# A change to a kernel

A Trainium2 kernel in Tile for eight cores. Each change is traced through the code before it is run; then its result is given, and at the end why.

## The inputs

From the reference program:

~~~python
kernel_name = 'mk_flamingo_gated_d1_seqx_r4_9703c6'
~~~

The reference program's inputs, by name, type and shape, before any split over the cores:

~~~text
x: bfloat16 [8, 256, 512]
ctx_2048: bfloat16 [8, 256, 512]
g_xattn: bfloat16 [1]
g_ffn: bfloat16 [1]
L0_xattn_ssm_kernel: bfloat16 [32, 512]
L0_xattn_D: bfloat16 [32]
L0_ffn_W1: bfloat16 [6, 2048, 512]
L0_ffn_B1: bfloat16 [6, 2048]
L0_ffn_W2: bfloat16 [6, 512, 2048]
L0_ffn_B2: bfloat16 [6, 512]
L0_ffn_LN_G: bfloat16 [5, 512]
L0_ffn_LN_B: bfloat16 [5, 512]
~~~

## The kernel

This version passes the check below.

~~~python
from concourse import mybir
import concourse.bass as bass
from concourse.ap import AP
from concourse.masks import make_identity
BF = mybir.dt.bfloat16
F32 = mybir.dt.float32
I32 = mybir.dt.int32
ALU = mybir.AluOpType
ACT = mybir.ActivationFunctionType
ALLC = ("core_a", "core_b", "hbm")
GROUPS = [list(range(8))]
NB = 6
EPS = 1e-5
MAGIC = float(0x5F3759DF)
def input_shard_spec():
    return {
        "x": (None, ALLC, None),
        "ctx_2048": (None, ALLC, None),
        "L0_xattn_ssm_kernel": (ALLC, None),
        "L0_xattn_D": (ALLC,),
        "L0_ffn_W1": (None, "hbm", ("core_a", "core_b")),
        "L0_ffn_W2": (None, None, ALLC),
    }
def view(ap, dims, offset=0):
    return AP(tensor=ap.tensor, offset=ap.offset + offset, ap=[list(ap.ap[0])] + [list(d) for d in dims])
def kernel(tc, ins, outs):
    nc = tc.nc
    W1, W2 = ins["L0_ffn_W1"], ins["L0_ffn_W2"]
    ssm = ins["L0_xattn_ssm_kernel"]
    out = outs[0]
    def rsqrt_steps(pool, v, shape, tag, dt=F32):
        y = pool.tile(shape, F32, name="nw_y" + tag)
        a = pool.tile(shape, F32, name="nw_a" + tag)
        h = pool.tile(shape, F32, name="nw_h" + tag)
        p = pool.tile(shape, F32, name="nw_p" + tag)
        r = pool.tile(shape, dt, name="nw_r" + tag)
        c = 0.375 ** 0.5
        V = nc.vector
        return r, [
            lambda: V.tensor_scalar(y[:].bitcast(I32), v.bitcast(I32), -0.5, MAGIC, ALU.mult, ALU.add),
            lambda: V.tensor_tensor(a[:], y[:], y[:], ALU.mult),
            lambda: V.scalar_tensor_tensor(h[:], a[:], c, v, ALU.mult, ALU.mult),
            lambda: V.scalar_tensor_tensor(p[:], h[:], -10.0 / 3.0 * c, h[:], ALU.add, ALU.mult),
            lambda: V.scalar_tensor_tensor(r[:], p[:], 1.875, y[:], ALU.add, ALU.mult),
        ]
    PE, ACTE, DVE, SP = mybir.EngineType.PE, mybir.EngineType.Activation, mybir.EngineType.DVE, mybir.EngineType.SP
    with (
        tc.sbuf_pool(name="const", bufs=1) as cp,
        tc.sbuf_pool(name="wb", bufs=3) as wb,
        tc.sbuf_pool(name="stage", bufs=2) as sp,
        tc.sbuf_pool(name="act", bufs=2) as ap_,
        tc.sbuf_pool(name="small", bufs=1) as sm,
        tc.psum_pool(name="psa", bufs=4) as psa,
        tc.psum_pool(name="psb", bufs=3) as psb,
        tc.psum_pool(name="pss", bufs=1) as pss,
        tc.tile_pool(name="dram", bufs=1, space=bass.MemoryType.DRAM) as dp,
        tc.manual_schedule(engines={PE, ACTE, DVE, SP}),
    ):
        nc.scalar.preload_act_table(ACT.Gelu)
        xr = cp.tile([128, 2, 512], BF, name="xr")
        cr = cp.tile([128, 2, 512], BF, name="cr")
        xf = ins["x"][:, :, :].rearrange("b r l -> (b r) l")
        cf = ins["ctx_2048"][:, :, :].rearrange("b r l -> (b r) l")
        s4 = cp.tile([4, 640], BF, name="s4")
        d4 = cp.tile([4, 1], BF, name="d4")
        T = cp.tile([128, 4, 512], BF, name="T")
        s_ = ssm[:, :]
        gg = cp.tile([128, 2], BF, name="gg")
        nc.sync.dma_start(out=s4[:, 128:640], in_=ssm[:, :])
        nc.scalar.dma_start(out=d4[:], in_=ins["L0_xattn_D"][:].rearrange("(p o) -> p o", o=1))
        nc.sync.dma_start(out=cr[:, 0], in_=cf[0:128])
        nc.scalar.dma_start(out=cr[:, 1], in_=cf[128:256])
        nc.sync.dma_start(out=T[:, :, 128:256], in_=AP(tensor=s_.tensor, offset=s_.offset + 1, ap=[[1, 128], [512, 4], [1, 128]]))
        nc.scalar.dma_start(out=xr[:, 0], in_=xf[0:128])
        w1n, w2n = {}, {}
        def load_w1(blk, eng=nc.sync):
            w1n[blk] = sp.tile([128, 8, 128], BF, name="w1n")
            eng.dma_start(out=w1n[blk][:].rearrange("p q d -> p (q d)"), in_=W1[blk].rearrange("(p q) d -> p (q d)", p=128))
        def load_w2(blk, eng=nc.sync):
            w2n[blk] = sp.tile([128, 4, 256], BF, name="w2n")
            eng.dma_start(out=w2n[blk][:].rearrange("p q h -> p (q h)"), in_=W2[blk].rearrange("(p q) h -> p q h", p=128))
        def load_w(blk, eng=nc.sync):
            load_w1(blk, eng)
            load_w2(blk, eng)
        nc.vector.memset(s4[:, 0:128], 0.0)
        ident = cp.tile([128, 128], BF, name="ident")
        make_identity(nc, ident[:])
        onesm = cp.tile([128, 128], BF, name="onesm")
        nc.vector.memset(onesm[:], 1.0 / 512.0)
        def warm(n):
            junk = psb.tile([128, 2, 128], F32, name="pb")
            for _ in range(n):
                nc.tensor.matmul(junk[:, 0], lhsT=onesm[:], rhs=onesm[:], start=True, stop=True)
        warm(24)
        perm = cp.tile([128, 4, 12, 4], BF, name="perm")
        idv = ident[:].rearrange("p (b h r) -> p h r b", b=4, h=4)
        for h in range(4):
            nc.vector.tensor_copy(perm[:, h, 0:8], idv[:, h])
        nc.vector.tensor_copy(perm[:, :, 8:12].rearrange("p h r b -> p h (r b)"), perm[:, :, 0:4].rearrange("p h r b -> p h (r b)"))
        w1b, w2b = {}, {}
        def gather(dst, parts):
            with tc.collective(replica_groups=GROUPS, shared_outs=[dst[:]], sems=1) as cc:
                (recv,) = cc.sems
                inc = 0
                for d, s, rep, kw in parts:
                    inc += cc.remote_dma_broadcast_einops(d, s, remote_sem=recv, repeat=rep, **kw)
                cc.wait_inc(recv, inc, acquire=[dst[:]])
        def prep(blk, which):
            if which == 1:
                t = sp.tile([128, 4, 32, 8], BF, name="w1t")
                src = t[:].rearrange("p a j q -> p a (j q)")
                def step(i):
                    nc.vector.transpose(t[:, 2 * i:2 * i + 2].rearrange("p a j q -> p q a j"),
                                        w1n[blk][:].rearrange("p q (a i) -> p q a i", a=4)[:, :, 2 * i:2 * i + 2])
            else:
                t = sp.tile([128, 4, 2, 32, 4], BF, name="w2t")
                src = t[:].rearrange("p a e j q -> p a (e j q)")
                def step(i):
                    nc.vector.transpose(t[:, :, i].rearrange("p a j q -> p q a j"),
                                        w2n[blk][:].rearrange("p q (e a i) -> p e q a i", e=2, a=4)[:, i])
            return src, step
        def send(blk, which, src):
            w = (w1b, w2b)[which - 1]
            buf = w[blk] = wb.tile([128, 8, 4, 256], BF, name="wbuf")
            gather(buf, [(buf[32 * a:32 * a + 32], src[:, a, :], "R (b i) x -> S i R b x", dict(sizes=dict(b=4))) for a in range(4)])
        def send_first(srcs):
            bufs = [wb.tile([128, 8, 4, 256], BF, name="wbuf") for _ in srcs]
            w1b[0], w2b[0] = bufs
            with tc.collective(replica_groups=GROUPS, shared_outs=[b[:] for b in bufs], sems=2) as cc:
                incs = [cc.remote_dma_broadcast_einops(b[:].rearrange("p r b x -> p r (b x)"), t, remote_sem=sem, repeat="R p f -> S p R f")
                        for b, t, sem in zip(bufs, srcs, cc.sems)]
                for b, sem, inc in zip(bufs, cc.sems, incs):
                    cc.wait_inc(sem, inc, acquire=[b[:]])
        nc.vector.tensor_tensor(s4[:, 128:129], s4[:, 128:129], d4[:], ALU.add)
        for h in range(4):
            sv = s4[h:h + 1, :]
            (nc.sync if h < 2 else nc.gpsimd).dma_start(out=T[:, h, 0:128], in_=AP(tensor=sv.tensor, offset=sv.offset + 1, ap=[list(sv.ap[0]), [1, 128], [1, 128]]))
        g_ = ins["g_xattn"][:]
        nc.sync.dma_start(out=gg[:, 0:1], in_=AP(tensor=g_.tensor, offset=g_.offset, ap=[[0, 128], [1, 1]]))
        nc.sync.dma_start(out=T[:, :, 256:512], in_=AP(tensor=s_.tensor, offset=s_.offset + 129, ap=[[1, 128], [512, 4], [1, 256]]))
        load_w1(0)
        nc.sync.dma_start(out=xr[:, 1], in_=xf[128:256])
        load_w2(0)
        g_ = ins["g_ffn"][:]
        nc.sync.dma_start(out=gg[:, 1:2], in_=AP(tensor=g_.tensor, offset=g_.offset, ap=[[0, 128], [1, 1]]))
        cx = [cp.tile([128, 4, 4, 48], BF, name="cx%d" % t) for t in range(2)]
        qx = [cp.tile([128, 4, 4, 48], BF, name="qx%d" % t) for t in range(2)]
        def to_feature(src, dst, t, rev, dve=True, late=None):
            for l2 in range(2):
                ps = psa.tile([128, 2, 192], F32, name="pa")
                for i in range(2):
                    lb = 2 * l2 + i
                    s = (3 - lb) if rev else lb
                    nc.tensor.matmul(ps[:, i], lhsT=src[:, t, 128 * s:128 * s + 128], rhs=perm[:].rearrange("p h r b -> p (h r b)"),
                                     start=(i == 0), stop=True, skip_group_check=True)
                o = dst[t][:, 2 * l2:2 * l2 + 2].rearrange("p l h c -> p l (h c)")
                if late is not None:
                    late.append(lambda o=o, ps=ps: nc.scalar.copy(o, ps[:]))
                elif l2 == 0 and dve:
                    nc.vector.tensor_copy(o, ps[:])
                else:
                    nc.scalar.copy(o, ps[:])
        kv = {}
        def make_kv(eng, t, mb):
            if mb == 0:
                kv[t] = ap_.tile([128, 4, 4, 160], BF, name="kv", bufs=2)
            c0 = cx[t][:, mb, :, 0:32]
            eng.tensor_tensor(
                view(kv[t][:, mb], [[160, 4], [32, 5], [1, 32]]),
                view(c0, [[48, 4], [0, 5], [1, 32]]),
                view(c0, [[48, 4], [4, 5], [1, 32]]), ALU.mult)
        crev = cp.tile([128, 2, 512], BF, name="crev")
        for t in range(2):
            nc.vector.tensor_copy(crev[:, t], cr[:, t, ::-1])
        to_feature(crev, cx, 0, True)
        to_feature(crev, cx, 1, True, dve=False)
        warm(8)
        tg = cp.tile([128, 2], F32, name="tg")
        q = cp.tile([128, 2, 512], BF, name="q")
        def q_tasks(t):
            st_ = sm.tile([128, 6], F32, name="bst%d" % t)
            mv = sm.tile([128, 2], F32, name="mv%d" % t)
            ve = sm.tile([128, 1], F32, name="ve%d" % t)
            rsg = sm.tile([128, 1], F32, name="rsg%d" % t)
            r, steps = rsqrt_steps(sm, ve[:], [128, 1], "q%d" % t)
            return [
                lambda: nc.vector.bn_stats(st_[:], xr[:, t]),
                lambda: nc.vector.bn_aggr(mv[:], st_[:]),
                lambda: nc.vector.tensor_scalar(ve[:], mv[:, 1:2], EPS, None, ALU.add),
            ] + steps + [
                lambda: nc.vector.tensor_tensor(rsg[:], r[:], tg[:, 0:1], ALU.mult),
                lambda: nc.vector.tensor_scalar(q[:, t], xr[:, t], mv[:, 0:1], rsg[:], ALU.subtract, ALU.mult),
            ]
        firsts = []
        def w1_first():
            psw = psb.tile([128, 8, 128], BF, name="pb")
            for q_ in range(8):
                nc.tensor.transpose(psw[:, q_], w1n[0][:, q_], ident[:])
            w1x = sp.tile([128, 4, 32, 8], BF, name="w1t")
            firsts.append(w1x[:].rearrange("p b j q -> p (b j q)"))
            return lambda: nc.scalar.copy(w1x[:], psw[:].rearrange("p q (b j) -> p b j q", b=4))
        Q = q_tasks(0)
        make_kv(nc.vector, 0, 0)
        Q[0]()
        make_kv(nc.vector, 0, 1)
        for f in Q[1:8]:
            f()
        make_kv(nc.gpsimd, 0, 2)
        make_kv(nc.gpsimd, 0, 3)
        for mb in range(4):
            make_kv(nc.gpsimd, 1, mb)
        def w2_first():
            w2x = sp.tile([128, 4, 2, 32, 4], BF, name="w2t")
            for e in range(2):
                psw = psb.tile([128, 4, 128], BF, name="pb")
                for q_ in range(4):
                    nc.tensor.transpose(psw[:, q_], w2n[0][:, q_, 128 * e:128 * e + 128], ident[:])
                nc.scalar.copy(w2x[:, :, e], psw[:].rearrange("p q (k j) -> p k j q", k=4))
            firsts.append(w2x[:].rearrange("p k e j q -> p (k e j q)"))
        b1n = cp.tile([96, 128], BF, name="b1n")
        nc.sync.dma_start(out=b1n[:], in_=ins["L0_ffn_B1"][:, :].rearrange("b (g c) -> (b g) c", c=128))
        pn = cp.tile([64, 128], BF, name="pn")
        nc.sync.dma_start(out=pn[0:24], in_=ins["L0_ffn_B2"][:, :].rearrange("b (k c) -> (b k) c", c=128))
        nc.sync.dma_start(out=pn[24:44], in_=ins["L0_ffn_LN_G"][:, :].rearrange("b (k c) -> (b k) c", c=128))
        nc.sync.dma_start(out=pn[44:64], in_=ins["L0_ffn_LN_B"][:, :].rearrange("b (k c) -> (b k) c", c=128))
        load_w(1)
        def ln_state(half):
            return sm.tile([128, 2, 4, 128], BF, name="zq%d" % half)
        def ln_tasks(half, zq, blk, res):
            o = {}
            def sums():
                a = sm.tile([128, 2, 2, 128], BF, name="zs%d" % half)
                nc.vector.tensor_tensor(a[:], zq[:, :, 0:2], zq[:, :, 2:4], ALU.add)
                o["s"] = sm.tile([128, 2, 128], BF, name="zt%d" % half)
                nc.vector.tensor_tensor(o["s"][:], a[:, :, 0], a[:, :, 1], ALU.add)
            def stat1(i):
                t_ = (psb, pss)[i].tile([128, 128], F32, name=("pb", "st")[i])
                o["mean" if i == 0 else "msq"] = t_[:]
                for k in range(4):
                    nc.tensor.matmul(t_[:], lhsT=onesm[:], rhs=zq[:, i, k], start=(k == 0), stop=(k == 3))
            def stat():
                o["st"] = pss.tile([128, 2, 128], F32, name="st")
                o["mean"], o["msq"] = o["st"][:, 0], o["st"][:, 1]
                nc.tensor.matmul(o["st"][:].rearrange("p a b -> p (a b)"), lhsT=onesm[:], rhs=o["s"][:].rearrange("p a b -> p (a b)"), start=True, stop=True)
            def msq():
                o["m2"] = sm.tile([128, 128], F32, name="m2%d" % half)
                nc.scalar.activation(o["m2"][:], o["mean"], ACT.Square)
            def cent():
                o["t"] = sm.tile([128, 4, 128], BF, name="lt%d" % half)
                nc.vector.tensor_tensor(o["t"][:], zq[:, 0], o["mean"].unsqueeze(1).broadcast_to([128, 4, 128]), ALU.subtract)
            def rsq():
                v = sm.tile([128, 128], F32, name="lv%d" % half)
                nc.vector.scalar_tensor_tensor(v[:], o["msq"], EPS, o["m2"][:], ALU.add, ALU.subtract)
                o["r"], steps = rsqrt_steps(sm, v[:], [128, 128], "l%d" % half, BF)
                for f in steps:
                    f()
            def rsq_cent():
                o["t"] = sm.tile([128, 4, 128], BF, name="lt%d" % half)
                v = sm.tile([128, 128], F32, name="lv%d" % half)
                nc.vector.scalar_tensor_tensor(v[:], o["msq"], EPS, o["m2"][:], ALU.add, ALU.subtract)
                o["r"], steps = rsqrt_steps(sm, v[:], [128, 128], "l%d" % half, BF)
                for k in range(5):
                    if k < 4:
                        nc.vector.tensor_tensor(o["t"][:, k], zq[:, 0, k], o["mean"], ALU.subtract)
                    steps[k]()
            def norm():
                o["x"] = ap_.tile([128, 4, 128], BF, name="xh%d" % half)
                nc.vector.tensor_tensor(o["x"][:], o["t"][:], o["r"][:].unsqueeze(1).broadcast_to([128, 4, 128]), ALU.mult)
                if blk is None:
                    res[half] = o["x"]
                else:
                    res[half] = ap_.tile([128, 4, 128], BF, name="xo%d" % half)
            def aff():
                if blk is None:
                    return
                for k in range(4):
                    gc = PT[:, 24 + blk * 4 + k:25 + blk * 4 + k]
                    bc = PT[:, 44 + blk * 4 + k:45 + blk * 4 + k]
                    if k % 2 == 0:
                        nc.vector.tensor_scalar(res[half][:, k], o["x"][:, k], gc, bc, ALU.mult, ALU.add)
                    else:
                        nc.scalar.activation(res[half][:, k], o["x"][:, k], ACT.Identity, bias=bc, scale=gc)
            return dict(sums=sums, stat=stat, stat1=stat1, msq=msq, cent=cent, rsq=rsq, rsq_cent=rsq_cent, norm=norm, aff=aff)
        ys, att, x1, xcur, x1tok, pr = {}, {}, {}, {}, {}, {}
        first = {}
        def conv(t, lb):
            ys[t, lb] = ap_.tile([128, 4, 160], BF, name="ys", bufs=6)
            for h2 in range(2):
                y = psa.tile([128, 2, 160], F32, name="pa")
                for i in range(2):
                    for mb in range(lb + 1):
                        u = lb - mb
                        nc.tensor.matmul(y[:, i], lhsT=T[:, 2 * h2 + i, 128 * u:128 * u + 128], rhs=kv[t][:, mb, 2 * h2 + i, :],
                                         start=(i == 0 and mb == 0), stop=(mb == lb), skip_group_check=True)
                nc.scalar.copy(ys[t, lb][:, 2 * h2:2 * h2 + 2], y[:])
        def prods(t, lb, mid=()):
            p = pr[t, lb] = ap_.tile([128, 4, 256], BF, name="pr", bufs=4)
            y = ys[t, lb]
            qa = qx[t][:, lb, :, 0:32]
            if mid:
                mid[0]()
            nc.vector.tensor_tensor(view(p[:], [[256, 4], [32, 5], [1, 32]]), view(y[:], [[160, 4], [32, 5], [1, 32]]),
                                    view(qa, [[48, 4], [0, 5], [1, 32]]), ALU.mult)
            if mid:
                mid[1]()
            (nc.gpsimd if t else nc.vector).tensor_tensor(view(p[:], [[256, 4], [32, 3], [1, 32]], 160), view(y[:], [[160, 4], [32, 3], [1, 32]], 32),
                                    view(qa, [[48, 4], [4, 3], [1, 32]], 4), ALU.mult)
        def combine(t, lb):
            if t not in att:
                first[t] = lb
                att[t] = psb.tile([128, 4, 128], F32, name="pb")
            p = pr[t, lb]
            o = att[t][:, lb]
            mm = [(o, xr[:, t, 128 * lb:128 * lb + 128], perm[:, :, 0:8].rearrange("p h r b -> p h (r b)"))]
            for d in range(5):
                n = (8 - d) * 4
                mm.append((view(o, [[32, 4], [1, n]], 4 * d), ident[:], p[:, :, 32 * d:32 * d + n]))
                if d:
                    mm.append((view(o, [[32, 4], [1, 4 * d]]), ident[:], p[:, :, 32 * d + n:32 * d + 32]))
            for d in range(3):
                mm.append((o, ident[:], p[:, :, 160 + 32 * d:192 + 32 * d]))
            for i, (oo, l, r) in enumerate(mm):
                nc.tensor.matmul(oo, lhsT=l, rhs=r, start=(lb == first[t] and i == 0), stop=(i == len(mm) - 1), skip_group_check=True)
        def att_out(t):
            zq = x1[t] = cp.tile([128, 2, 4, 128], BF, name="x1_%d" % t)
            av = att[t][:].rearrange("p k (r b) -> p k r b", b=4)
            (nc.vector.tensor_copy if t else nc.scalar.copy)(zq[:, 0].rearrange("p k (b r) -> p k r b", b=4), av)
            nc.vector.tensor_tensor(zq[:, 1], zq[:, 0], zq[:, 0], ALU.mult)
            return ln_tasks(t, zq, None, xcur)
        conv(0, 0)
        nc.scalar.activation(tg[:, 0:1], gg[:, 0:1], ACT.Tanh)
        for f in Q[8:]:
            f()
        conv(0, 1)
        conv(0, 2)
        w1x_copy = w1_first()
        Q = q_tasks(1)
        Q[0]()
        to_feature(q, qx, 0, False)
        w1x_copy()
        conv(0, 3)
        prods(0, 0, Q[1:3])
        prods(0, 1, Q[3:5])
        w2_first()
        send_first(firsts)
        combine(0, 0)
        prods(0, 2, Q[5:7])
        combine(0, 1)
        prods(0, 3, Q[7:9])
        Q[9]()
        early = {w: prep(1, w) for w in (1, 2)}
        early[1][1](0)
        combine(0, 2)
        combine(0, 3)
        L = att_out(0)
        late = []
        to_feature(q, qx, 1, False, late=late)
        conv(1, 0)
        L["stat1"](0)
        L["msq"]()
        for f in late:
            f()
        conv(1, 1)
        L["stat1"](1)
        conv(1, 2)
        conv(1, 3)
        nc.scalar.activation(tg[:, 1:2], gg[:, 1:2], ACT.Tanh)
        psp = psb.tile([128, 160], BF, name="pb")
        nc.tensor.transpose(psp[:, 0:96], b1n[:], ident[0:96, 0:96])
        nc.tensor.transpose(psp[:, 96:160], pn[:], ident[0:64, 0:64])
        B1T = cp.tile([128, 96], F32, name="B1T")
        nc.scalar.copy(B1T[:], psp[:, 0:96])
        PT = cp.tile([128, 64], F32, name="PT")
        nc.scalar.copy(PT[:], psp[:, 96:160])
        L["rsq_cent"]()
        L["norm"]()
        prods(1, 0)
        warm(6)
        prods(1, 1)
        prods(1, 2)
        prods(1, 3)
        early[1][1](1)
        b2row = cp.tile([128, 512], BF, name="b2row")
        bl = ins["L0_ffn_B2"][5:6, :]
        def load_b2():
            nc.scalar.dma_start(out=b2row[:], in_=AP(tensor=bl.tensor, offset=bl.offset, ap=[[0, 128], [1, 512]]))
        def w1_phase(blk, half, at):
            h = ap_.tile([128, 16, 128], BF, name="h%d" % half, bufs=1)
            x = xcur[half]
            for hb in range(16):
                g, e = hb // 2, hb % 2
                ps = psa.tile([128, 128], F32, name="pa")
                for k in range(4):
                    nc.tensor.matmul(ps[:], lhsT=w1b[blk][:, k * 2 + g // 4, g % 4, 128 * e:128 * e + 128],
                                     rhs=x[:, k], start=(k == 0), stop=(k == 3))
                nc.scalar.activation(h[:, hb], ps[:], ACT.Gelu, bias=B1T[:, blk * 16 + hb:blk * 16 + hb + 1])
                for f in at.get(hb, ()):
                    f()
            return h
        def w2_phase(blk, half, h, at):
            zq = ln_state(half)
            x = xcur[half]
            for k in range(4):
                ps = psb.tile([128, 128], F32, name="pb")
                for hb in range(16):
                    g, e = hb // 2, hb % 2
                    nc.tensor.matmul(ps[:], lhsT=w2b[blk][:, g, k, 128 * e:128 * e + 128], rhs=h[:, hb],
                                     start=(hb == 0), stop=(hb == 15))
                nc.vector.scalar_tensor_tensor(zq[:, 0, k], ps[:], PT[:, blk * 4 + k:blk * 4 + k + 1], x[:, k],
                                               ALU.add, ALU.add)
                if k == 1:
                    nc.scalar.activation(zq[:, 1, 0:2], zq[:, 0, 0:2], ACT.Square)
                for f in at.get(k, ()):
                    f()
            L = ln_tasks(half, zq, blk, xcur)
            L["sq"] = lambda: nc.vector.tensor_tensor(zq[:, 1, 2:4], zq[:, 0, 2:4], zq[:, 0, 2:4], ALU.mult)
            return L
        def x1_tok(half):
            ps = psb.tile([128, 512], BF, name="pb")
            for k in range(4):
                nc.tensor.transpose(ps[:, 128 * k:128 * k + 128], x1[half][:, 0, k], ident[:])
            x1tok[half] = cp.tile([128, 512], BF, name="x1tok%d" % half)
            nc.scalar.copy(x1tok[half][:], ps[:])
        base, rds = {}, {}
        def make_base(half):
            ps = psb.tile([128, 512], BF, name="pb")
            for k in range(4):
                nc.tensor.transpose(ps[:, 128 * k:128 * k + 128], xcur[half][:, k], ident[:])
            t0 = sm.tile([128, 512], F32, name="bs0", bufs=1)
            nc.vector.tensor_tensor(t0[:], ps[:], b2row[:], ALU.add)
            base[half] = sm.tile([128, 512], F32, name="bs1_%d" % half, bufs=1)
            nc.vector.scalar_tensor_tensor(base[half][:], t0[:], tg[:, 1:2], x1tok[half][:], ALU.mult, ALU.add)
        def out_piece(blk, half, h, d0, dn, cc):
            ps = psb.tile([128, dn], F32, name="pb")
            k0, kn = d0 // 128, dn // 128
            for hb in range(16):
                g, e = hb // 2, hb % 2
                nc.tensor.matmul(ps[:], lhsT=h[:, hb], rhs=w2b[blk][:, g, k0:k0 + kn, 128 * e:128 * e + 128],
                                 start=(hb == 0), stop=(hb == 15))
            ot = sm.tile([128, dn], BF, name="ot%d_%d" % (half, d0), bufs=1)
            nc.vector.scalar_tensor_tensor(ot[:], ps[:], tg[:, 1:2], base[half][:, d0:d0 + dn], ALU.mult, ALU.add)
            i = 2 * half + d0 // 256
            rd = rds[0][:, i]
            sem = cc.sems[i]
            inc = cc.remote_dma_broadcast_einops(rd, ot[:], remote_sem=sem, repeat="R p f -> S p R f")
            return lambda: store(half, d0, dn, rd, sem, inc, cc)
        def store(half, d0, dn, rd, sem, inc, cc):
            cc.wait_inc(sem, inc, acquire=[rd])
            for b in range(4):
                (nc.scalar if half and b % 2 else nc.sync).dma_start(
                    out=out[4 * half + b, :, d0:d0 + dn].rearrange("(R r) l -> r R l", R=8), in_=rd[32 * b:32 * b + 32])
        def sched(L):
            return {0: [L["sq"], L["sums"]] if "sq" in L else [L["sums"]], 7: [L["stat"]],
                    8: [L["msq"], L["cent"], L["rsq"], L["norm"]], 15: [L["aff"]]}
        def add(at, i, f):
            at.setdefault(i, []).append(f)
        def add_prep(a2, blk, which, k):
            if blk < NB:
                src, step = prep(blk, which)
                add(a2, k, lambda: step(0))
                add(a2, k + 1, lambda: (step(1), send(blk, which, src)))
        at = {}
        for i, lb in enumerate((0, 1, 2, 3)):
            add(at, 1 + i, lambda lb=lb: combine(1, lb))
        LB = []
        add(at, 5, lambda: LB.append(att_out(1)))
        add(at, 5, lambda: LB[0]["sums"]())
        add(at, 13, lambda: LB[0]["stat"]())
        add(at, 12, lambda: [early[2][1](i) for i in range(2)])
        for nm in ("msq", "cent"):
            add(at, 15, lambda nm=nm: LB[0][nm]())
        Lprev = None
        for blk in range(NB - 1):
            for half in range(2):
                a1, a2 = {}, {}
                if blk == 0 and half == 0:
                    a1 = at
                else:
                    a1 = sched(Lprev)
                if half == 0:
                    if blk == 0:
                        for nm in ("rsq", "norm"):
                            add(a2, 0, lambda nm=nm: LB[0][nm]())
                        add(a2, 1, lambda: send(1, 1, early[1][0]))
                        add(a2, 1, lambda: send(1, 2, early[2][0]))
                    else:
                        add_prep(a2, blk + 1, 2, 0)
                else:
                    add_prep(a2, blk + 2, 1, 0)
                if half == 0 and blk == 0:
                    add(a2, 0, lambda: load_w(2, nc.scalar))
                    add(a2, 0, load_b2)
                elif half == 0 and blk + 2 < NB:
                    load_w(blk + 2)
                h = w1_phase(blk, half, a1)
                if blk == 1:
                    add(a2, 3, lambda: x1_tok(half))
                Lprev = w2_phase(blk, half, h, a2)
        blk = NB - 1
        rds[0] = wb.tile([128, 4, 8, 256], BF, name="wbuf")
        with tc.collective(replica_groups=GROUPS, shared_outs=[rds[0][:]], sems=4) as cc:
            pend = []
            for half in range(2):
                a1 = sched(Lprev) if half == 0 else {}
                if half:
                    add(a1, 8, pend.pop(0))
                    add(a1, 15, pend.pop(0))
                h = w1_phase(blk, half, a1)
                make_base(half)
                for d0 in (0, 256):
                    pend.append(out_piece(blk, half, h, d0, 256, cc))
            for f in pend:
                f()
~~~

## The check

Each version is built for the chip and then run in the instruction-level simulator with its race detector on. The run must end, and the outputs must be finite and agree with the reference within bounds. A version can fail by a data race, a semaphore race, a deadlock, NaN or inf, wrong values, a read of memory that it has not written, or a refusal by the build. The simulator fills memory that was never written with NaN and refuses most reads of bytes that still belong to an earlier tile. Tile gives a tile its slot at its first write; tiles of one tag take their slots in the order in which the code first writes them, while other ready work may be reordered; a deadlock over slots is found when the kernel is built.

## Change 1, to the kernel above

~~~diff
--- before.py
+++ after.py
@@ -1,7 +1,9 @@
 from concourse import mybir
 import concourse.bass as bass
 from concourse.ap import AP
+from concourse.libnrt import PhysicalAddress, get_dma_mask_from_physical
 from concourse.masks import make_identity
+from concourse.replica_groups import logical_to_physical_core_id
 BF = mybir.dt.bfloat16
 F32 = mybir.dt.float32
 I32 = mybir.dt.int32
@@ -372,18 +374,14 @@
         nc.scalar.copy(B1T[:], psp[:, 0:96])
         PT = cp.tile([128, 64], F32, name="PT")
         nc.scalar.copy(PT[:], psp[:, 96:160])
+        prods(1, 0)
         L["rsq_cent"]()
         L["norm"]()
-        prods(1, 0)
-        warm(6)
+        combine(1, 0)
         prods(1, 1)
         prods(1, 2)
         prods(1, 3)
         early[1][1](1)
-        b2row = cp.tile([128, 512], BF, name="b2row")
-        bl = ins["L0_ffn_B2"][5:6, :]
-        def load_b2():
-            nc.scalar.dma_start(out=b2row[:], in_=AP(tensor=bl.tensor, offset=bl.offset, ap=[[0, 128], [1, 512]]))
         def w1_phase(blk, half, at):
             h = ap_.tile([128, 16, 128], BF, name="h%d" % half, bufs=1)
             x = xcur[half]
@@ -415,21 +413,20 @@
             L = ln_tasks(half, zq, blk, xcur)
             L["sq"] = lambda: nc.vector.tensor_tensor(zq[:, 1, 2:4], zq[:, 0, 2:4], zq[:, 0, 2:4], ALU.mult)
             return L
-        def x1_tok(half):
-            ps = psb.tile([128, 512], BF, name="pb")
+        base, rds = {}, {}
+        def make_xb(half):
+            t0 = sm.tile([128, 4, 128], F32, name="bs0", bufs=1)
+            xb = sm.tile([128, 4, 128], BF, name="xb%d" % half, bufs=1)
             for k in range(4):
-                nc.tensor.transpose(ps[:, 128 * k:128 * k + 128], x1[half][:, 0, k], ident[:])
-            x1tok[half] = cp.tile([128, 512], BF, name="x1tok%d" % half)
-            nc.scalar.copy(x1tok[half][:], ps[:])
-        base, rds = {}, {}
+                nc.vector.tensor_scalar(t0[:, k], xcur[half][:, k], PT[:, (NB - 1) * 4 + k:(NB - 1) * 4 + k + 1], tg[:, 1:2], ALU.add, ALU.mult)
+            nc.vector.tensor_tensor(xb[:], t0[:], x1[half][:, 0], ALU.add)
+            base[half] = xb
         def make_base(half):
             ps = psb.tile([128, 512], BF, name="pb")
             for k in range(4):
-                nc.tensor.transpose(ps[:, 128 * k:128 * k + 128], xcur[half][:, k], ident[:])
-            t0 = sm.tile([128, 512], F32, name="bs0", bufs=1)
-            nc.vector.tensor_tensor(t0[:], ps[:], b2row[:], ALU.add)
-            base[half] = sm.tile([128, 512], F32, name="bs1_%d" % half, bufs=1)
-            nc.vector.scalar_tensor_tensor(base[half][:], t0[:], tg[:, 1:2], x1tok[half][:], ALU.mult, ALU.add)
+                nc.tensor.transpose(ps[:, 128 * k:128 * k + 128], base[half][:, k], ident[:])
+            base[half] = sm.tile([128, 512], BF, name="bs1_%d" % half, bufs=1)
+            nc.scalar.copy(base[half][:], ps[:])
         def out_piece(blk, half, h, d0, dn, cc):
             ps = psb.tile([128, dn], F32, name="pb")
             k0, kn = d0 // 128, dn // 128
@@ -439,16 +436,23 @@
                                  start=(hb == 0), stop=(hb == 15))
             ot = sm.tile([128, dn], BF, name="ot%d_%d" % (half, d0), bufs=1)
             nc.vector.scalar_tensor_tensor(ot[:], ps[:], tg[:, 1:2], base[half][:, d0:d0 + dn], ALU.mult, ALU.add)
-            i = 2 * half + d0 // 256
-            rd = rds[0][:, i]
-            sem = cc.sems[i]
-            inc = cc.remote_dma_broadcast_einops(rd, ot[:], remote_sem=sem, repeat="R p f -> S p R f")
-            return lambda: store(half, d0, dn, rd, sem, inc, cc)
-        def store(half, d0, dn, rd, sem, inc, cc):
-            cc.wait_inc(sem, inc, acquire=[rd])
-            for b in range(4):
-                (nc.scalar if half and b % 2 else nc.sync).dma_start(
-                    out=out[4 * half + b, :, d0:d0 + dn].rearrange("(R r) l -> r R l", R=8), in_=rd[32 * b:32 * b + 32])
+            return half, d0, dn, ot
+        def send_out(pieces, cc):
+            core0 = lambda arm: PhysicalAddress.from_phys(logical_to_physical_core_id(arm.logical - arm.logical % 8, 0))
+            mask = lambda a, b: get_dma_mask_from_physical(a.phys, b.phys)
+            for arm in tc.SwitchCoreId([mybir.EngineType.Pool], n=128):
+                to = core0(arm)
+                for i, (half, d0, dn, ot) in enumerate(pieces):
+                    cc.remote_dma(rds[0][:, i, arm.logical % 8], ot[:], remote_sem=cc.sems[i], pid=to.pnc, routing_id=to.rid,
+                                  dma_engine_mask=mask(arm.pa, to))
+                if arm.logical % 8 == 0:
+                    total = sum(mask(PhysicalAddress.from_phys(arm.pa.host_device_id * 8 + c), to).bit_count() for c in range(8))
+                    for i in range(len(pieces)):
+                        cc.wait_inc(cc.sems[i], total, acquire=[rds[0][:, i]])
+            for i, (half, d0, dn, ot) in enumerate(pieces):
+                for b in range(4):
+                    (nc.scalar if half and b % 2 else nc.sync).dma_start(
+                        out=out[4 * half + b, :, d0:d0 + dn].rearrange("(R r) l -> r R l", R=8), in_=rds[0][32 * b:32 * b + 32, i])
         def sched(L):
             return {0: [L["sq"], L["sums"]] if "sq" in L else [L["sums"]], 7: [L["stat"]],
                     8: [L["msq"], L["cent"], L["rsq"], L["norm"]], 15: [L["aff"]]}
@@ -460,11 +464,11 @@
                 add(a2, k, lambda: step(0))
                 add(a2, k + 1, lambda: (step(1), send(blk, which, src)))
         at = {}
-        for i, lb in enumerate((0, 1, 2, 3)):
+        for i, lb in enumerate((1, 2, 3)):
             add(at, 1 + i, lambda lb=lb: combine(1, lb))
         LB = []
-        add(at, 5, lambda: LB.append(att_out(1)))
-        add(at, 5, lambda: LB[0]["sums"]())
+        add(at, 4, lambda: LB.append(att_out(1)))
+        add(at, 4, lambda: LB[0]["sums"]())
         add(at, 13, lambda: LB[0]["stat"]())
         add(at, 12, lambda: [early[2][1](i) for i in range(2)])
         for nm in ("msq", "cent"):
@@ -489,25 +493,19 @@
                     add_prep(a2, blk + 2, 1, 0)
                 if half == 0 and blk == 0:
                     add(a2, 0, lambda: load_w(2, nc.scalar))
-                    add(a2, 0, load_b2)
                 elif half == 0 and blk + 2 < NB:
                     load_w(blk + 2)
                 h = w1_phase(blk, half, a1)
-                if blk == 1:
-                    add(a2, 3, lambda: x1_tok(half))
                 Lprev = w2_phase(blk, half, h, a2)
         blk = NB - 1
         rds[0] = wb.tile([128, 4, 8, 256], BF, name="wbuf")
         with tc.collective(replica_groups=GROUPS, shared_outs=[rds[0][:]], sems=4) as cc:
-            pend = []
+            pieces = []
             for half in range(2):
                 a1 = sched(Lprev) if half == 0 else {}
-                if half:
-                    add(a1, 8, pend.pop(0))
-                    add(a1, 15, pend.pop(0))
+                add(a1, 10, lambda: make_xb(half))
                 h = w1_phase(blk, half, a1)
                 make_base(half)
                 for d0 in (0, 256):
-                    pend.append(out_piece(blk, half, h, d0, 256, cc))
-            for f in pend:
-                f()
+                    pieces.append(out_piece(blk, half, h, d0, 256, cc))
+            send_out(pieces, cc)
~~~

### Trace

1. The diff, hunk by hunk.
 - Imports: `PhysicalAddress`, `get_dma_mask_from_physical`, `logical_to_physical_core_id`.
 - After `PT`: `prods(1, 0)` moves ahead of `rsq_cent`/`norm`; `warm(6)` goes; `combine(1, 0)` is issued early (tag "pb", `att[1]`). `b2row` and `load_b2` go.
 - `x1_tok` goes; `make_xb` is new (tags "bs0", "xb0/1"); `make_base` now transposes `base[half]` and writes a BF "bs1".
 - `out_piece` returns a tuple and no longer sends. `send_out` replaces `store`: per-core arms on Pool, `remote_dma` to one core, waits on one core, then the stores.
 - `at`: combines at 1, 2, 3; `att_out(1)` and `sums` at 4.
 - The block loop loses `load_b2` and `x1_tok`. The last block adds `make_xb` at hb 10 and calls `send_out` once.

2. PSUM tag "pb", 3 slots. Around the hunk the first writes are `att[0]`, the `stat1(0)` tile, `psp`, then formerly the warm junk, now `att[1]`. `att[1]` takes `att[0]`'s slot. Its last reader is `nc.scalar.copy` in `att_out(0)`, issued earlier on ScalarE and waiting on nothing later. The next "pb" tiles are those of `w2_phase` block 0: k=0 takes the `stat1(0)` slot (last read in `rsq_cent`), k=1 takes `psp`'s (read by the `B1T` and `PT` copies), k=2 takes `att[1]`'s, read by `att_out(1)` at hb 4 of the preceding `w1_phase`. No cycle forms.

3. Does `combine(1, 0)` have its operands? It reads `pr[1, 0]`, written by `prods(1, 0)` on DVE and GpSimd just above; that reads `ys[1, 0]` and `qx[1]`, written by ScalarE in `conv(1, 0)` and the `late` list. `first[1] = 0`, so the first matmul has start=True and clears the bank's bits. Combines 1 to 3 start False in disjoint columns of `att[1]` and so overwrite on clear bits, as the Trainium skill's PSUM page describes. In between, PE writes only "pa" tiles, in other banks. Closed.

4. Does `rsq_cent` suffer from following `prods(1, 0)`? It reads `mean`, `msq` and `m2`, all produced before by `stat1` and `msq`. DVE only does it later. `at[4]` runs `att_out(1)` after `combine(1, 3)` at 3. Closed by `for i, lb in enumerate((1, 2, 3))`.

5. `make_xb(half)`: the lambda reads `half` late, but it is called within `w1_phase` of the same iteration. For half 0 at hb 10, `xcur[0]` was finished by `aff` at hb 15 of block 4's half 1. For half 1, `xcur[1]` gets its `aff` at hb 15 of half 0. `norm` at hb 8 of half 0 sets only `res[1]`, so `xcur[0]` is intact. The PT column is 20+k, inside 0..23 for B2. The value is (x + b2)·tg + x1, and the output adds tg·psum: the old formula, with one more BF rounding. PT and tg are fp32 [128,1] scalars sharing a dtype. "bs0" has one slot; its reader precedes the second half's writes on DVE.

6. `make_base`: four BF transposes into a [128, 512] BF tile, 1 KiB, one bank, even unit-step runs; ScalarE copies it out, a legal PSUM read. `base[half]` is rebound only after the transposes. `x1[half][:, 0]` comes from the `cp` pool and lives on. The removed `x1tok` and `b2row` have no readers left. SBUF shrinks: three BF tiles of 512 go, the two "bs1" halve, and two `xb` are added. Closed.

7. `send_out`, the sends. `rds[0][:, i, arm.logical % 8]` is [128, 256], the shape of `ot`. `to = core0(arm)` is built from `arm.logical - arm.logical % 8`, so every core's four pieces go to the group's core 0 alone. On core 0, slots [i, 0..7] are all filled: the layout that the old "S p R f" gave. `total` sums the engine counts of eight senders; whether one `remote_dma` adds exactly that bit count is not on the printed lines.

8. `send_out`, the waits. `if arm.logical % 8 == 0` encloses every `cc.wait_inc`. Only core 0 waits and acquires. Formerly every core ran `cc.wait_inc(sem, inc, acquire=[rd])`, after a broadcast that wrote every core's `rds`.

9. `send_out`, the stores. `for i, (half, d0, dn, ot) in enumerate(pieces)` with `for b in range(4)` stands outside the SwitchCoreId loop, so it runs on all eight cores: 16 DMAs reading `rds[0][32*b:32*b+32, i]`. On core 0 these bytes are the gathered ones. On cores 1 to 7, who wrote them? The tile is made by `rds[0] = wb.tile(...)`; no local instruction writes it, and every `remote_dma` targets core 0. So no writer exists there.

10. What do those bytes hold on core 3, say? The "wbuf" tiles count w1b[k] = 2k, w2b[k] = 2k+1, so `rds` is number 12 and with 3 buffers takes the slot of number 9, `w2b[4]`. The stores would read old W2 data of an earlier tile, on every schedule. Could `shared_outs=[rds[0][:]]` count as a write? It names the target of a collective and moves no byte; the builder's view may be satisfied by core 0's `acquire`, but the bytes on cores 1 to 7 remain another tile's.

11. Could the stores on cores 1 to 7 be harmless because only core 0's `out` is compared? That is not printed. Even so, a simulator that refuses reads of an earlier tile's bytes meets the read itself before any comparison; if it does not refuse it, stale weights land in seven cores' outputs and would be wrong values if those are compared.

12. Weighing. The PSUM and SBUF reorderings, the new base and the layout on core 0 hold. The certain fault is the unconditional store on seven cores from a buffer that nothing fills there. It should be met as a read of bytes of another tile, ahead of wrong values. The remaining doubts are the semaphore total, and whether the simulator looks at cores other than 0; the latter is the road to a pass.

Verdict before the run: it reads memory that it has not written, or goes out of bounds (chance of passing: 36 in 100).

### Result

The version read memory that it had not written, or went out of bounds.

~~~text
concourse.bass_interp.WorkerFailure: Worker process crashed during simulation: 6 (exit code 1), 7 (exit code 1), 8 (exit code 1)
Worker 6 raised RuntimeError: Attempt to read data for sbuf tensor wbuf_2754 (id: 248) accessed memory that's potentially conflicting with
- wbuf_2085 (line 126, id: 201)
(The other workers' errors are in this exception's `raised`, and on stderr.)
~~~

## Trying a fix

Steps 9 and 10 found this. In the message, `wbuf_2754` (id 248) is `rds[0]`; `wbuf_2085` (id 201), line 126, is the earlier weight tile made in `send`. Workers 6, 7 and 8 likely simulate receiverless cores. The stores belong in the arm that receives, hence on Pool.

~~~diff
--- before.py
+++ after.py
@@ -450,8 +450,8 @@
                     for i in range(len(pieces)):
                         cc.wait_inc(cc.sems[i], total, acquire=[rds[0][:, i]])
-            for i, (half, d0, dn, ot) in enumerate(pieces):
-                for b in range(4):
-                    (nc.scalar if half and b % 2 else nc.sync).dma_start(
-                        out=out[4 * half + b, :, d0:d0 + dn].rearrange("(R r) l -> r R l", R=8), in_=rds[0][32 * b:32 * b + 32, i])
+                    for i, (half, d0, dn, ot) in enumerate(pieces):
+                        for b in range(4):
+                            nc.gpsimd.dma_start(
+                                out=out[4 * half + b, :, d0:d0 + dn].rearrange("(R r) l -> r R l", R=8), in_=rds[0][32 * b:32 * b + 32, i])
         def sched(L):
             return {0: [L["sq"], L["sums"]] if "sq" in L else [L["sums"]], 7: [L["stat"]],
~~~

Only the receiving core now reads `rds[0]`, and its 16 stores wait for their piece's `total`. Pool is the engine the switch covers, and the core's own sends precede the stores, so no wait circles back. The risks are a check that compares `out` on all eight cores, seven of which now leave it unwritten, a `total` that differs from the real increments, and the build's handling of many Pool DMAs inside arms. These keep the chance moderate. Chance of passing: 66 in 100.

The patched version passed the check.

The run confirms that stores inside the receiving arm close the refused read; it was not run on a chip. The patch cures the fault: cores 1 to 7 no longer read `rds[0]`. Their `out` stays unwritten and the check passed, so it does not require it. Given up are the stores' two issuing queues, sync and scalar: all 16 now come from Pool.

## Why change 1 failed

The deciding rule is the checker's: most reads of bytes that still belong to an earlier tile are refused, and the stores' reads of `rds[0]` are among them. `cc.wait_inc` cannot help, because it declares counts and moves no bytes; a dependent after the join waits for the largest count over the arms, which gives cores 1 to 7 no data. Before the change the broadcast filled every core's `rds[0]`. By the code, a chip would store the old weights without an error.

The trace in hindsight. Steps 9 and 10 decided it, and their slot count holds: 12 mod 3 = 9 mod 3. Step 8 is false in "Only core 0 waits and acquires": `wait_inc` executes nothing, and the join pads the other arms to core 0's total, so in the failing version the stores on every core carry the wait; the missing data remains the fault. The other counts hold on recounting: 16 stores, PT column 20+k, the "pb" order. The result settles step 12's doubt: cores other than 0 are examined for reads. In the patched version cores 1 to 7 store nothing to `out` and the check passes, which answers step 11 so far: the check does not need stores from those cores. The semaphore total of step 7 rested on unprinted lines; the passing run of the unchanged line supports it in the simulator.

To carry over. When a broadcast becomes a send to one core, check that every reader of the receive buffer, inside the per-core arms or after them, either runs only on the receiving core or reads bytes that something has written, on the reader's own core, in the tile it reads; and check that those are the bytes meant.
